# A change to a kernel

A Trainium2 kernel in raw Bass. Each change is traced through the code before it is run; then its result is given, and at the end why.

## The inputs

From the reference program:

~~~python
kernel_name = 'mk_seq_postln_d1_jaxref_r4_444ed0'
_drawn_inputs = setup_inputs
def setup_inputs(seed: int=0):
    np.random.seed(seed)
    _w = jnp.asarray
    def _L0_attn_setup():
        import jax, jax.numpy as jnp
        import numpy as np
        STAGES = 3
        CAUSAL = True
        def sine_positional_encoding(T, D, dtype=jnp.float32):
            pos = jnp.arange(T, dtype=dtype)[:, None]
            i = jnp.arange(D)[None, :]
            angle = pos / jnp.power(jnp.asarray(10000.0, dtype), (2 * (i // 2)).astype(dtype) / D)
            return jnp.where(i % 2 == 0, jnp.sin(angle), jnp.cos(angle))
        key = jax.random.key(seed)
        kX, kWp, kbp, kWf, kbf = jax.random.split(key, 5)
        B, T, D = (4, 1024, 256)
        X = jax.random.normal(kX, (B, T, D), dtype=jnp.float32)
        Wp = jax.random.normal(kWp, (D, (STAGES + 1) * D), dtype=jnp.float32) / np.sqrt(D)
        bp = jnp.zeros(((STAGES + 1) * D,), dtype=jnp.float32)
        Wf = jax.random.normal(kWf, (D, STAGES * D), dtype=jnp.float32) / np.sqrt(D)
        bf = jnp.zeros((STAGES * D,), dtype=jnp.float32)
        return {'X': X, 'Wp': Wp, 'bp': bp, 'Wf': Wf, 'bf': bf}
    _L0_attn_in = _L0_attn_setup()
    def _L0_ffn_setup():
        import jax, jax.numpy as jnp
        import numpy as np
        DIM = 256
        HIDDEN = 768
        SCALE = 1.0 / 127.0
        def _dequant(w_int, dtype):
            return w_int.astype(dtype) * jnp.asarray(SCALE, dtype)
        key = jax.random.key(seed)
        k_x, k_g, k_u, k_d = jax.random.split(key, 4)
        x = jax.random.normal(k_x, (4, 512, DIM), dtype=jnp.float32)
        w_gate = jax.random.randint(k_g, (HIDDEN, DIM), -127, 128, dtype=jnp.int32)
        w_up = jax.random.randint(k_u, (HIDDEN, DIM), -127, 128, dtype=jnp.int32)
        w_down = jax.random.randint(k_d, (DIM, HIDDEN), -127, 128, dtype=jnp.int32)
        return {'x': x, 'w_gate': w_gate, 'w_up': w_up, 'w_down': w_down}
    _L0_ffn_in = _L0_ffn_setup()
    _d = {'L0_attn_X': _L0_attn_in['X'], 'L0_attn_Wp': _L0_attn_in['Wp'], 'L0_attn_bp': _L0_attn_in['bp'], 'L0_attn_Wf': _L0_attn_in['Wf'], 'L0_attn_bf': _L0_attn_in['bf'], 'L0_ffn_w_gate': _L0_ffn_in['w_gate'], 'L0_ffn_w_up': _L0_ffn_in['w_up'], 'L0_ffn_w_down': _L0_ffn_in['w_down']}
    _x0 = _d['L0_attn_X']
    _d['L0_attn_X'] = jax.random.normal(jax.random.fold_in(jax.random.key(seed), 1), (4, 2048, 256), dtype=_x0.dtype)
    del _x0
    return _d
def setup_inputs(seed=0):
    import zlib
    import numpy as np
    out = dict(_drawn_inputs(seed))
    spreads = {'L0_attn_bp': (0.0, 0.1), 'L0_attn_bf': (0.0, 0.1)}
    factors = {}
    for name, (base, spread) in spreads.items():
        noise = np.random.default_rng([zlib.crc32(name.encode()), seed]).standard_normal(out[name].shape)
        drawn = base * np.exp(spread * noise) if base else spread * noise
        out[name] = jnp.asarray(drawn.astype(out[name].dtype))
    for name, factor in factors.items():
        out[name] = (out[name] * factor).astype(out[name].dtype)
    return out
~~~

## The kernel

This version passes the check below. Parts that the changes do not touch are left out, as marked.

~~~python
from contextlib import ExitStack
import numpy as np
import concourse.bass as bass
from concourse import mybir
F32 = mybir.dt.float32
F16 = mybir.dt.float16
I32 = mybir.dt.int32
F32R = mybir.dt.float32r
ALU = mybir.AluOpType
ACT = mybir.ActivationFunctionType
P = 128
NB, T, D = 4, 2048, 256
NS = 3
NA = T // P
NG, CG = 4, 64
W = NB * CG
KEEP = 47
NF = P // 2
NU = NS * NG
NE = NA - 1
NQ, CQ = 8, 8
QW = CQ * NB
NSUB, CS = 4, 16
TSLOT = 3
XTS = 3
XSS = 4
PBK = 4
KT = D // P
NL = 2 * P
HID = 768
HM = HID // P
NTOK = NB * P
NSEG = 8
EPS = 1e-5
XS = 2.0 ** 10
HS = 2.0 ** -2
QS = 1.0 / 127.0
def program(nc, XT, X, WP, BP, WF, BFC, BFR, POSR, CM, CB, EF, EI, ONES, IDENT, WGT, WUT, WDT, OUT):
    fscr_ap = nc.dram_tensor("filter_rows", [NS * D, NL * 2], F16).ap()
    gate_ap = nc.dram_tensor("gates", [NS, NA, P, NG * W], F32).ap()
    with ExitStack() as ctx:
        def sb(name, shape, dt=F32, scope=ctx):
            return scope.enter_context(nc.sbuf_tensor(name, shape, dt))
        def sem(name):
            return ctx.enter_context(nc.semaphore(name))
        def turned(i):
            return i % 2
        def taps(m):
            return slice(0, P) if turned(m // 2) else slice(P - 1, NL - 1)
        bank = [ctx.enter_context(nc.psum_tensor(f"bank{i}", [P, 512], F32)) for i in range(8)]
        y = sb("y", [P, NG, NA, W])
        ones = sb("ones", [P, P])
# ... lines 53 to 59 left out
        rs = sb("rs", [P, 2, NB])
# ... lines 61 to 70 left out
            zz = sb("zz", [P, NB, D], F32, ffn)
            oo = sb("oo", [P, 2, NB, D], F32, ffn)
        ef = sb("ef", [P, NA, 2, P], F16)
        ei = sb("ei", [P, 2, T])
        wfx = sb("wfx", [P, NU, 2, CG])
        bfr = sb("bfr", [P, NS * D])
        prod = sb("prod", [P, 3, 2, W])
        xt = sb("xt", [P, XTS, KT, NB, P])
        with ExitStack() as ffn:
            ident = sb("ident", [P, P], F32, ffn)
            wi = sb("wi", [P, 2, HID], I32, ffn)
            xr = sb("xr", [P, 2, NB, D], F32, ffn)
            wq = sb("wq", [P, 3, 2 * HID], F16, ffn)
            xh = sb("xh", [P, 2, KT, NTOK], F16, ffn)
            xl = sb("xl", [P, 2, KT, NTOK], F16, ffn)
            x1 = sb("x1", [P, 2, NB, D], F32, ffn)
            x1n = sb("x1n", [P, 3, NB, D], F32, ffn)
        xs = sb("xs", [P, XSS, 2, KT, P], F32R)
        bp = sb("bp", [P, (NS + 1) * D])
        posr = sb("posr", [P, 2, 2, P])
        bfc = sb("bfc", [P, NS * D // P])
        cb = sb("cb", [P, 4])
        cm = sb("cm", [P, 2, 2, P])
        wf = sb("wf", [P, 2, NS * D])
        spare = sb("spare", [P, 512])
        yh0 = sb("yh0", [P, NA, W], F16)
        yl0 = sb("yl0", [P, NA, W], F16)
# ... lines 98 to 100 left out
        with nc.sbuf_tensor("wps", [P, 2, KT, (NS + 1) * D], F32R) as wps:
# ... lines 102 to 105 left out
        wg = wq[:, 0].rearrange("p (k h) -> p k h", k=KT)
        wu = wq[:, 1].rearrange("p (k h) -> p k h", k=KT)
        wd = wq[:, 2].rearrange("p (k h) -> p k h", k=HM)
        wp = toep[:, 0].rearrange("p c l -> p (c l)").bitcast(F32).rearrange("p (k e) -> p k e", k=KT)
        st = toep[:, 1:3].rearrange("p u c l -> p (u c l)").bitcast(F32).rearrange("p (n s g w) -> p n s g w", n=2, s=2, g=NG)
        frow = yl0[:].rearrange("p a w -> p (a w)")[:, 0:NS * D // P * NL * 2].rearrange("p (m l h) -> p m l h", h=2, l=NL)
        ftmp = yh1[:].rearrange("p a w -> p (a w)").bitcast(F32)[:, 0:NS * D]
        b_state, b_out, b_y, b_norm = bank[1], bank[4:6], bank[6], bank[7]
        b_proj = bank[2:6]
        b_t, b_g, b_u, b_d = (bank[0], bank[6]), (bank[7], bank[2]), (bank[3], bank[1]), (bank[4], bank[5])
        s_wf = sem("s_wf")
        wp_in = sem("wp_in")
        bp_in = sem("bp_in")
        s_tab = sem("s_tab")
        s_ones = sem("s_ones")
        s_cm = sem("s_cm")
        c_done = sem("c_done")
        f_done = sem("f_done")
        f_zero = sem("f_zero")
# ... lines 125 to 146 left out
        yh_ready = sem("yh_ready")
        yl_ready = sem("yl_ready")
        toep_done = sem("toep_done")
        toep_out = sem("toep_out")
        st_done = sem("st_done")
        mult_done = sem("mult_done")
        r_done = sem("r_done")
        z_done = sem("z_done")
        gated = sem("gated")
        id_in = sem("id_in")
        w_in = [sem(f"w_in{k}") for k in range(2)]
        w_cast = sem("w_cast")
        xr_in = [sem(f"xr_in{k}") for k in range(2)]
        x1_ready = sem("x1_ready")
        stats = sem("stats")
        mean_ready = sem("mean_ready")
        var_ready = sem("var_ready")
        neg_ready = sem("neg_ready")
        root_ready = sem("root_ready")
        rstd = sem("rstd")
        const_ready = sem("const_ready")
        x1n_ready = sem("x1n_ready")
        tr_done = sem("tr_done")
        xh_ready = sem("xh_ready")
        xl_ready = sem("xl_ready")
        g_done = sem("g_done")
        u_done = sem("u_done")
        sg_ready = sem("sg_ready")
        hf_ready = sem("hf_ready")
        hh_ready = sem("hh_ready")
        hl_ready = sem("hl_ready")
        d_done = sem("d_done")
# ... lines 179 to 184 left out
        NT = NA * NB
        c_bank = (bank[6], bank[7], bank[1])
        def scale(u):
            return scl[:, u % 3:u % 3 + 1].bitcast(F32)
        def unscale(u):
            return iscl[:, u % 3:u % 3 + 1].bitcast(F32)
        def slot(s):
            return (s - NSUB) % TSLOT
        def b_toep(u, q):
            return bank[2] if u and q % 2 else bank[0]
        def loads(s):
            return 16 * ((s - NSUB - 1) // TSLOT + 1)
        def staged(m):
            return 16 * (m // 2 + 1)
        def add_x(eng, k):
            eng.tensor_tensor(x1[:, k % 2].rearrange("p b (g c) -> p b g c", g=NG),
                              y[:, :, k, :].rearrange("p g (c b) -> p b g c", b=NB),
                              xr[:, k % 2].rearrange("p b (g c) -> p b g c", g=NG), ALU.add).then_inc(x1_ready, 1)
        def count1(k):
            return 3 if k == 0 else k * 2 + 2
        def count2(k):
            return k * 2 + 3 if k + 2 < NA else NA + k
        with nc.Block() as block:
            @block.sync
            def _(sp):
                def load_x(m):
                    sp.dma_start(xt[:, m % XTS], XT[:, :, m % NA]).then_inc(xt_in[m % XTS], 16)
                def load_filter(s):
                    u, j = s // NSUB, s % NSUB
                    i, g = u // NG, u % NG
                    src = bass.AP(tensor=fscr_ap.tensor, offset=(i * D + g * CG + j * CS) * (2 * NL),
                                  ap=[[2, P], [2 * NL, CS], [1, 2 * P]])
                    sp.dma_start(toep[:, slot(s)], src).then_inc(toep_in[slot(s)], 16)
                def load_piece(q):
                    src = bass.AP(tensor=fscr_ap.tensor, offset=q * CQ * (2 * NL), ap=[[2, P], [2 * NL, CQ], [1, 2 * P]])
                    sp.dma_start(toep[:, 0, q % 2 * CQ:(q % 2 + 1) * CQ], src).then_inc(piece_in[q % 2], 16)
                def load_gate(u, q):
                    sp.dma_start(gate[:, 4 * q:4 * q + 4], gate_ap[u // NG, 4 * q:4 * q + 4, :, u % NG * W:(u % NG + 1) * W]
                                 .rearrange("a p w -> p a w")).then_inc(gate_in[q], 16)
                def load_rows(k):
                    sp.dma_start(xr[:, k % 2], xview[:, k]).then_inc(xr_in[k % 2], 16)
                def load_weights(e):
                    sp.dma_start(wi[:, e % 2].rearrange("p (k h) -> p k h", k=w_src[e].shape[1]), w_src[e]).then_inc(
                        w_in[e % 2], 16)
# ... lines 229 to 235 left out
                for m in range(2 * NA):
# ... lines 237 to 253 left out
                    if p == 1 and a in (12, 14):
                        sp.wait_ge(toep_done, NQ - 1 + (a - 12) // 2)
                        load_piece(NQ + (a - 12) // 2)
                    sp.wait_ge(proj_used, NB * (m + 1))
# ... lines 258 to 268 left out
                sp.wait_ge(g_out[1], NA // 2 * 48)
                load_filter(NSUB + 2)
                load_gate(0, 3)
                for u in range(NU):
                    if u == NU - 2:
                        load_rows(0)
                        load_weights(0)
                        load_weights(1)
                        load_rows(1)
                        sp.dma_start(ident[:], IDENT).then_inc(id_in, 16)
                    for j in range(4):
                        s = NSUB * (u + 1) + j
                        if s + TSLOT < NU * NSUB:
                            sp.wait_ge(toep_done, 2 * s + 2)
                            load_filter(s + TSLOT)
                        if u < NU - 1:
                            if u < NU - NG:
                                sp.wait_ge(sq_done, NG * NSEG + u * NSEG + 2 * j + 2)
                            else:
                                sp.wait_ge(gated, u * NA + 4 * j + 4)
                            load_gate(u + 1, j)
                def store(k):
                    sp.wait_ge(oo_ready, k * NB + NB + 1)
                    sp.dma_start(oview[:, k], oo[:, k % 2]).then_inc(out_done[k % 2], 16)
                for e in range(2, 6):
                    sp.wait_ge(w_cast, e - 1)
                    load_weights(e)
                for k in range(3):
                    sp.wait_ge(x1_ready, k + 1)
                    load_rows(k + 2)
                for k in range(NA):
                    if k + 5 < NA:
                        sp.wait_ge(x1_ready, k + 4)
                        load_rows(k + 5)
                    store(k)
                sp.wait_ge(out_done[0], NA // 2 * 16)
                sp.wait_ge(out_done[1], NA // 2 * 16)
            @block.tensor
            def _(pe):
                def project(n):
                    p = n // NT
                    pe.wait_ge(x_lo, n + 1)
                    if n >= PBK:
                        pe.wait_ge(proj_used, n - PBK + 1)
                    for k in range(KT):
                        if n == 0:
                            pe.wait_ge(wp_lo, k + 1)
                        for q, (hx, hw) in enumerate(((0, 0), (0, 1), (1, 0))):
                            mm = pe.matmul(b_proj[n % PBK][:, :], xs[:, n % XSS, hx, k, :],
                                           wps[:, hw, k, p * 512:(p + 1) * 512],
                                           start=(k == 0 and q == 0), stop=(k == KT - 1 and q == 2))
                    mm.then_inc(proj_done, 1)
                def state(u, k):
                    n = u * NE + k
                    e0 = k if turned(u // NG) else NA - 1 - k
                    if k == 0:
                        pe.wait_ge(yl_ready, NQ * (u + 1))
                    if n >= 1:
                        pe.wait_ge(mult_done, n)
                    for q, (e, v) in enumerate(((0, yh), (0, yl), (1, yh))):
                        mm = pe.matmul(b_state[:, 0:W], ef[:, e0, e, :], v[u % 2][:, k, :],
                                       start=(k == 0 and q == 0), stop=(k == NE - 1 and q == 2), skip_group_check=True)
                    mm.then_inc(st_done, 1)
                def toeplitz(u, q, part):
                    m = u * NQ + q
                    s = u * NSUB + q // 2
                    if part == 0:
# ... lines 336 to 342 left out
                        if m >= 1:
                            pe.wait_ge(toep_out, m if m <= NQ else m - 1)
                    for c in range(part * CQ // 2, (part + 1) * CQ // 2):
                        lag = toep[:, slot(s) if u else 0, q % 2 * CQ + c, :].rearrange("p (t h) -> p h t", h=2)
# ... lines 347 to 351 left out
                    if part == 1:
                        mm.then_inc(toep_done, 1)
                def norm(u):
                    pe.wait_ge(sq_done, NG * NSEG if u < NG else NG * NSEG + (u - NG + 1) * NSEG)
                    pe.matmul(b_norm[:, 0:NSEG], ones[:], nrm[:, u % NG, :],
                              start=True, stop=True).then_inc(norm_done, 1)
                def readout(u, a):
                    n = u * NE + a - 1
                    e0 = NA - 1 - a if turned(u // NG) else a
                    if n >= 2:
                        pe.wait_ge(z_done, n - 1)
                    pe.wait_ge(mult_done, n + 1)
                    for h in range(2):
                        mm = pe.matmul(b_out[n % 2][:, 0:W], ei[:, h, e0 * P:(e0 + 1) * P], prod[:, n % 3, h, :],
                                       start=(h == 0), stop=(h == 1))
                    mm.then_inc(r_done, 1)
                def transposes(k):
                    pe.wait_ge(x1n_ready, k * NB + NB)
                    if k >= 1:
                        pe.wait_ge(xl_ready, k * KT)
                    for t in range(KT):
                        for b in range(NB):
                            mm = pe.transpose(b_t[t][:, b * P:(b + 1) * P], x1n[:, k % 3, b, t * P:(t + 1) * P], ident[:])
                        mm.then_inc(tr_done, 1)
                def ffn_up(k, m, wt, dst):
                    pe.wait_ge(xh_ready, k * KT + KT)
                    pe.wait_ge(xl_ready, k * KT + KT)
                    for t in range(KT):
                        for v in (xh, xl):
                            mm = pe.matmul(dst[:, :], wt[:, t, m * P:(m + 1) * P], v[:, k % 2, t, :],
                                           start=(t == 0 and v is xh), stop=(t == KT - 1 and v is xl))
                    return mm
                def gate_part(k, m):
                    if m >= 2 or k >= 1:
                        pe.wait_ge(sg_ready, k * HM + m - 1)
                    ffn_up(k, m, wg, b_g[m % 2]).then_inc(g_done, 1)
                def up_part(k, m):
                    if m >= 2 or k >= 1:
                        pe.wait_ge(hf_ready, k * HM + m - 1)
                    ffn_up(k, m, wu, b_u[m % 2]).then_inc(u_done, 1)
                def down(k):
                    pe.wait_ge(hh_ready, k * HM + HM)
                    pe.wait_ge(hl_ready, k * HM + HM)
                    pe.wait_ge(zz_ready, k * 2 + 1)
                    for b in range(NB):
                        for m in range(HM):
                            for h in (hh, hl):
                                mm = pe.matmul(b_d[b // 2][:, (b % 2) * D:(b % 2 + 1) * D],
                                               h[:, k % 2, m, b * P:(b + 1) * P], wd[:, m, :],
                                               start=(m == 0 and h is hh), stop=(m == HM - 1 and h is hl))
                        if b % 2:
                            mm.then_inc(d_done, 1)
                for n in range(NT):
                    project(n)
# ... lines 406 to 435 left out
                for u in range(NU + 1):
                    for k in range(NA):
# ... lines 438 to 440 left out
                            toeplitz(u, NQ - 1, 1)
                        if u + 1 < NU:
                            if k % 2:
                                toeplitz(u + 1, k // 2, 0)
                            elif k:
                                toeplitz(u + 1, k // 2 - 1, 1)
                        if k == 1 and u + 2 < NU:
                            pe.wait_ge(norm_sum, u + 2)
                            norm(u + 2)
                        if k == 11 and u == NU - 1:
                            pe.wait_ge(id_in, 16)
                            pe.wait_ge(toep_out, NU * NQ)
                            transposes(0)
                        if k == 14 and u == NU - 1:
                            pe.wait_ge(w_cast, 6)
                            pe.wait_ge(norm_sum, NU)
                            gate_part(0, 0)
                        if k >= 2 and u < NU:
                            readout(u, k - 1)
                        if k == NA - 1 and u == NU - 1:
                            up_part(0, 0)
                            gate_part(0, 1)
                            pe.wait_ge(mult_done, NU * NE)
                            up_part(0, 1)
                        if k == 0 and u >= 1:
                            readout(u - 1, NA - 1)
                for k in range(NA):
                    for m in range(HM):
                        if m >= 2 or k >= 1:
                            gate_part(k, m)
                            up_part(k, m)
                        if m == 1:
                            if k + 1 < NA:
                                transposes(k + 1)
                            if k >= 1:
                                if k == 1:
                                    pe.wait_ge(z_done, NU * NE)
                                down(k - 1)
                down(NA - 1)
            @block.scalar
            def _(act):
                def split(n):
                    m, b = n // NB, n % NB
                    if b == 0:
                        act.wait_ge(xt_in[m % XTS], (m // XTS + 1) * 16)
                    if n >= XSS:
                        act.wait_ge(proj_done, n - XSS + 1)
                    src = xt[:, m % XTS][:, :, b, ::-1] if n < NT else xt[:, m % XTS][:, :, b, :]
                    nc.scalar.activation(xs[:, n % XSS, 0], src, ACT.Copy).then_inc(x_hi, 1)
                def weights(ks, cols):
                    nc.scalar.activation(wps[:, 0, ks, cols], wp[:, ks, cols], ACT.Copy).then_inc(wp_hi, 1)
                def first_squares(s):
                    act.wait_ge(proj_used, NB * (2 * s + 2))
                    for g in range(NG):
                        if NG * s + g:
                            act.wait_ge(sq_done, NG * s + g)
                        nc.scalar.activation(junk, y[:, g, 2 * s:2 * s + 2, :], ACT.Square,
                                             accum_out=nrm[:, g, s:s + 1]).then_inc(sq_done, 1)
                def high(u, q):
                    if q == 0:
                        act.wait_ge(scale_ready, u + 1)
                        if u >= 2:
                            act.wait_ge(st_done, (u - 1) * NE)
                    if u * NQ + q >= 1:
                        act.wait_ge(yl_ready, u * NQ + q)
                    cols = slice(q * QW, (q + 1) * QW)
                    nc.scalar.activation(b_y[:, :].rearrange("p (a w) -> p a w", w=QW), y[:, u % NG, :, cols], ACT.Copy,
                                         scale=scale(u)).then_inc(ys_ready, 1)
                    nc.scalar.activation(yh[u % 2][:, :, cols], y[:, u % NG, :, cols], ACT.Copy,
                                         scale=scale(u)).then_inc(yh_ready, 1)
                def evacuate(u, q):
                    m = u * NQ + q
                    act.wait_ge(toep_done, m + 1)
                    nc.scalar.activation(
                        y[:, u % NG, :, q * QW:(q + 1) * QW].rearrange("p a (c b) -> p c a b", b=NB),
                        b_toep(u, q)[:, :].rearrange("p (c a b) -> p c a b", c=CQ, b=NB), ACT.Copy,
                        scale=unscale(u)).then_inc(toep_out, 1)
                def square(u, s):
                    act.wait_ge(gated, u * NA + 2 * s + 2)
                    nc.scalar.activation(gate[:, 2 * s:2 * s + 2], y[:, u % NG, 2 * s:2 * s + 2], ACT.Square,
                                         accum_out=nrm[:, u % NG, s:s + 1]).then_inc(sq_done, 1)
                def cast(e):
                    act.wait_ge(w_in[e % 2], (e // 2 + 1) * 16)
                    nc.scalar.activation(wq[:, e // 2, e % 2 * HID:(e % 2 + 1) * HID], wi[:, e % 2], ACT.Copy).then_inc(
                        w_cast, 1)
                def split_x(k):
                    act.wait_ge(tr_done, k * KT + KT)
                    for t in range(KT):
                        nc.scalar.activation(xh[:, k % 2, t, :], b_t[t][:, :], ACT.Copy, scale=XS).then_inc(xh_ready, 1)
                def silu(k, m):
                    act.wait_ge(g_done, k * HM + m + 1)
                    if m >= 3 or k >= 1:
                        act.wait_ge(hf_ready, k * HM + m - 2)
                    nc.scalar.activation(sg[:, m % 3, :], b_g[m % 2][:, :], ACT.Silu, scale=QS / XS).then_inc(sg_ready, 1)
                def high_h(k, m):
                    act.wait_ge(hf_ready, k * HM + m + 1)
                    nc.scalar.activation(hh[:, k % 2, m, :], hf[:, m % 3, :], ACT.Copy).then_inc(hh_ready, 1)
                def normalise(dst, src, slot, b, done):
                    nc.scalar.activation(dst[:, b, :], src[:, b, :], ACT.Identity, bias=nb[:, slot, b:b + 1],
                                         scale=rs[:, slot, b:b + 1]).then_inc(done, 1)
                def norm1(k, parts):
                    act.wait_ge(rstd, k + 1 if k < 2 else count1(k - 2))
                    for b in parts:
                        normalise(x1n[:, k % 3], x1[:, k % 2], 0, b, x1n_ready)
                def norm2(k):
                    if k >= 2:
                        act.wait_ge(out_done[k % 2], k // 2 * 16)
                    act.wait_ge(rstd, count2(k + 1))
                    for b in range(NB):
                        normalise(oo[:, k % 2], zz, 1, b, oo_ready)
                act.dma_start(wp[:, :, 0:512], WP[:, :, 0:512]).then_inc(wp_in, 16)
                act.dma_start(bp[:], BP.partition_broadcast(P)).then_inc(bp_in, 16)
                for n in range(NT):
                    split(n)
# ... lines 555 to 606 left out
                        if u == NU - 1:
                            if 1 <= k <= 6:
                                cast(k - 1)
                            if k == 9:
                                norm1(0, range(NB))
                            if k == 11:
                                split_x(0)
                            if k == 13:
                                norm1(1, range(NB))
                for k in range(NA):
                    silu(k, 0)
                    silu(k, 1)
                    high_h(k, 0)
                    if k + 1 < NA:
                        split_x(k + 1)
                    high_h(k, 1)
                    silu(k, 2)
                    if k + 2 < NA and k >= 1:
                        act.wait_ge(zz_ready, k * 2 + 1)
                    for m in range(3, HM):
                        silu(k, m)
                        high_h(k, m - 1)
                        if m < HM - 1 and k + 2 < NA:
                            norm1(k + 2, range(2 * m - 6, 2 * m - 4))
                    high_h(k, HM - 1)
                    if k >= 1:
                        norm2(k - 1)
                norm2(NA - 1)
            @block.vector
            def _(dve):
                def weights(ks, cols, count):
                    dve.wait_ge(wp_hi, count)
                    nc.vector.tensor_tensor(wps[:, 1, ks, cols], wp[:, ks, cols], wps[:, 0, ks, cols].bitcast(F32),
                                            ALU.subtract).then_inc(wp_lo, 1)
                def collect(n):
                    p, m, b = n // NT, n // NB, n % NB
                    s, a = m % 2, m % NA
                    src = b_proj[n % PBK]
                    if b == 0 and m >= 2:
                        dve.wait_ge(g_out[s], staged(m - 2) if m - 2 < NA else NA // 2 * 16 + ((m - 2 - NA) // 2 + 1) * 32)
                    dve.wait_ge(proj_done, n + 1)
                    if p == 0:
# ... lines 649 to 652 left out
                        nc.vector.tensor_tensor(
                            st[:, s, 0].rearrange("p g (c b) -> p (g c) b", b=NB)[:, :, b],
                            src[:, D:2 * D], bp[:, D:2 * D], ALU.add).then_inc(proj_used, 1)
                    else:
                        nc.vector.tensor_tensor(
                            st[:, s].rearrange("p s g (c b) -> p (s g c) b", b=NB)[:, :, b],
                            src[:, :], bp[:, 2 * D:4 * D], ALU.add).then_inc(proj_used, 1)
                def factors(u):
                    dve.wait_ge(norm_done, u + 1)
# ... lines 662 to 672 left out
                def multiply(u, k):
                    n = u * NE + k
                    dve.wait_ge(st_done, n + 1)
                    if n >= 3:
                        dve.wait_ge(r_done, n - 2)
                    nc.vector.tensor_tensor(
                        prod[:, n % 3].rearrange("p r (c b) -> p r c b", b=NB),
                        b_state[:, 0:W].rearrange("p (c b) -> p c b", b=NB).unsqueeze(1).broadcast_to([P, 2, CG, NB]),
                        wfx[:, u].unsqueeze(3).broadcast_to([P, 2, CG, NB]), ALU.mult).then_inc(mult_done, 1)
                def coefficients(i):
                    dve.wait_ge(c_done, i + 1)
                    if i == 0:
                        dve.wait_ge(s_cm, 48)
                    for r in range(2):
                        sign = r == 1 and turned(i)
                        nc.vector.scalar_tensor_tensor(
                            out=wfx[:, i * NG:(i + 1) * NG, r, :],
                            in0=bfr[:, i * D:(i + 1) * D].rearrange("p (g c) -> p g c", c=CG),
                            scalar=cb[:, 2 * turned(i) + r:2 * turned(i) + r + 1],
                            in1=c_bank[i][:, r * D:(r + 1) * D].rearrange("p (g c) -> p g c", c=CG),
                            op0=ALU.mult, op1=ALU.subtract if sign else ALU.add).then_inc(wfx_ready, 1)
                def gather(u, a):
                    n = u * NE + a - 1
                    if a == 1:
                        dve.wait_ge(toep_out, NQ * (u + 1))
                    dve.wait_ge(r_done, n + 1)
                    nc.vector.scalar_tensor_tensor(
                        out=y[:, u % NG, a, :], in0=b_out[n % 2][:, 0:W], scalar=unscale(u),
                        in1=y[:, u % NG, a, :], op0=ALU.mult, op1=ALU.add).then_inc(z_done, 1)
                def low(u, q):
                    dve.wait_ge(yh_ready, u * NQ + q + 1)
                    cols = slice(q * QW, (q + 1) * QW)
                    dve.wait_ge(ys_ready, u * NQ + q + 1)
                    nc.vector.tensor_tensor(
                        yl[u % 2][:, :, cols], b_y[:, :].rearrange("p (a w) -> p a w", w=QW),
                        yh[u % 2][:, :, cols], ALU.subtract).then_inc(yl_ready, 1)
                def row_stats(src, slot, count):
                    for b in range(NB):
                        last = nc.vector.bn_stats(bst[:, slot, b, :], src[:, b, :])
                    last.then_inc(stats, 1)
                    dve.wait_ge(stats, count)
                    if count >= 2:
                        dve.wait_ge(rstd, count - 1 if count < 5 or count >= 2 * NA - 2 else count - 2)
                    nc.vector.memset(tick[:, 0:1], 0.0)
                    for b in range(NB):
                        last = nc.vector.bn_aggr(mv[:, slot, b, :], bst[:, slot, b, :])
                    last.then_inc(mean_ready, 1)
                def stats1(k, count):
                    dve.wait_ge(x1_ready, k + 1)
                    row_stats(x1[:, k % 2], 0, count)
                def low_x(k):
                    for t in range(KT):
                        dve.wait_ge(xh_ready, k * KT + t + 1)
                        nc.vector.scalar_tensor_tensor(out=xl[:, k % 2, t, :], in0=b_t[t][:, :], scalar=XS,
                                                       in1=xh[:, k % 2, t, :], op0=ALU.mult,
                                                       op1=ALU.subtract).then_inc(xl_ready, 1)
                def product(k, m):
                    dve.wait_ge(u_done, k * HM + m + 1)
                    dve.wait_ge(sg_ready, k * HM + m + 1)
                    if m >= 3 or k >= 1:
                        dve.wait_ge(hl_ready, k * HM + m - 2)
                    nc.vector.scalar_tensor_tensor(out=hf[:, m % 3, :], in0=b_u[m % 2][:, :], scalar=HS * QS / XS,
                                                   in1=sg[:, m % 3, :], op0=ALU.mult, op1=ALU.mult).then_inc(hf_ready, 1)
                def sum2(k):
                    dve.wait_ge(oo_ready, k * NB + 1)
                    for h in range(2):
                        dve.wait_ge(d_done, k * 2 + h + 1)
                        nc.vector.scalar_tensor_tensor(
                            out=zz[:, 2 * h:2 * h + 2, :], in0=b_d[h][:, :].rearrange("p (b c) -> p b c", b=2),
                            scalar=QS / HS, in1=x1n[:, k % 3, 2 * h:2 * h + 2, :], op0=ALU.mult,
                            op1=ALU.add).then_inc(zz_ready, 1)
                def stats2(k, count):
                    dve.wait_ge(zz_ready, k * 2 + 2 + 1)
                    row_stats(zz, 1, count)
                nc.vector.memset(minus[:], -1.0)
                nc.vector.memset(epst[:], EPS)
                nc.vector.memset(mhalf[:], -0.5).then_inc(const_ready, 1)
                dve.sem_inc(zz_ready, 1)
                dve.sem_inc(oo_ready, 1)
                for m in range(0, 6, 4):
                    nc.vector.memset(frow[:, m:m + 2, 0:P - 1, :], 0.0)
                    nc.vector.memset(frow[:, m:m + 2, NL - 1:NL, :], 0.0)
                nc.vector.memset(frow[:, 2:4, P:NL, :], 0.0).then_inc(f_zero, 1)
                weights(slice(0, 1), slice(0, 512), 1)
                weights(slice(1, 2), slice(0, 512), 2)
# ... lines 758 to 794 left out
                        if u < NU and k < NE:
                            multiply(u, k)
                        if k % 2 == 0 and u + 1 < NU:
                            low(u + 1, k // 2)
                        if u == NU - 1:
                            if k in (6, 9):
                                stats1((k - 6) // 3, (k - 6) // 3 + 1)
                            if k == 13:
                                low_x(0)
                for k in range(NA):
                    product(k, 0)
                    product(k, 1)
                    if k + 1 < NA:
                        low_x(k + 1)
                    if k + 2 < NA:
                        stats1(k + 2, count1(k))
                    if k >= 1:
                        sum2(k - 1)
                    product(k, 2)
                    product(k, 3)
                    if k >= 1:
                        stats2(k - 1, count2(k))
# ... lines 817 to 821 left out
            def _(pool):
                def apply(u, a):
                    if a == 0:
                        pool.wait_ge(toep_out, NQ * (u + 1))
                    else:
                        pool.wait_ge(z_done, u * NE + a)
                    if a % 4 == 0:
                        pool.wait_ge(gate_in[a // 4], (u + 1) * 16)
                    nc.gpsimd.tensor_tensor(y[:, u % NG, a, :], y[:, u % NG, a, :], gate[:, a, :],
                                            ALU.mult).then_inc(gated, 1)
                def add(k):
                    pool.wait_ge(xr_in[k % 2], (k // 2 + 1) * 16)
                    add_x(nc.gpsimd, k)
                def root(slot, count):
                    pool.wait_ge(mean_ready, count)
                    nc.gpsimd.tensor_tensor(rs[:, slot], mv[:, slot, :, 1], epst[:], ALU.add).then_inc(var_ready, 1)
                    nc.gpsimd.tensor_tensor(nb[:, slot], mv[:, slot, :, 0], minus[:], ALU.mult).then_inc(neg_ready, 1)
                    pool.wait_ge(var_ready, count)
                    nc.gpsimd.tensor_tensor(rs[:, slot], rs[:, slot], mhalf[:], ALU.pow).then_inc(root_ready, 1)
                    pool.wait_ge(root_ready, count)
                    pool.wait_ge(neg_ready, count)
                    nc.gpsimd.tensor_tensor(nb[:, slot], nb[:, slot], rs[:, slot], ALU.mult).then_inc(rstd, 1)
                def low_h(k, m):
                    pool.wait_ge(hh_ready, k * HM + m + 1)
                    nc.gpsimd.tensor_tensor(hl[:, k % 2, m, :], hf[:, m % 3, :], hh[:, k % 2, m, :],
                                            ALU.subtract).then_inc(hl_ready, 1)
                pool.wait_ge(const_ready, 1)
                for n in range(2 * NT):
                    m, b = n // NB, n % NB
                    src = xt[:, m % XTS][:, :, b, ::-1] if n < NT else xt[:, m % XTS][:, :, b, :]
                    pool.wait_ge(x_hi, n + 1)
                    nc.gpsimd.tensor_tensor(xs[:, n % XSS, 1], src, xs[:, n % XSS, 0].bitcast(F32),
                                            ALU.subtract).then_inc(x_lo, 1)
                first_applied = ([], [], [], [0], [1], [2], [3, 4], [5], [6], [7, 8]) + tuple([k - 1] for k in range(10, NA))
                for u in range(NU + 1):
                    for k in range(NA):
                        if k == 0 and u >= 1:
                            apply(u - 1, NA - 1)
                        for a in first_applied[k] if u == 0 else [k - 1]:
                            if u < NU and a >= 0:
                                apply(u, a)
                        if u == NU - 1 and k in (4, 7):
                            pool.wait_ge(gated, u * NA + (k - 4) // 3 + 1)
                            add((k - 4) // 3)
                        if u == NU - 1 and k in (8, 11):
                            root(0, (k - 8) // 3 + 1)
                pool.wait_ge(x1n_ready, NB)
                add(2)
                for k in range(NA):
                    low_h(k, 0)
                    low_h(k, 1)
                    if k + 2 < NA:
                        pool.wait_ge(x1n_ready, k * NB + 2 * NB)
                        root(0, count1(k))
                    if k + 3 < NA:
# ... lines 877 to 879 left out
                    if k >= 1:
                        pool.wait_ge(oo_ready, (k - 1) * NB + 1)
                        root(1, count2(k))
                    low_h(k, 4)
                    low_h(k, 5)
                pool.wait_ge(oo_ready, (NA - 1) * NB + 1)
                root(1, 2 * NA)
def tables():
# ... lines 888 to 912 left out
def kernel(L0_attn_X, L0_attn_Wp, L0_attn_bp, L0_attn_Wf, L0_attn_bf, L0_ffn_w_gate, L0_ffn_w_up, L0_ffn_w_down):
    import concourse.bacc as bacc
    from concourse.bass_utils import run_bass_kernel_spmd
    X = np.asarray(L0_attn_X)
# ... lines 917 to 920 left out
    arrays = {
        "XT": X.reshape(NB, NA, P, KT, P).transpose(4, 3, 1, 0, 2),
        "X": X,
        "WP": np.asarray(L0_attn_Wp)[:, cols].reshape(KT, P, (NS + 1) * D).transpose(1, 0, 2),
        "BP": np.asarray(L0_attn_bp)[cols],
        "WF": np.stack([wf[0::2], wf[1::2]], 1),
        "BFC": bf.reshape(NS * D // P, P).T,
        "BFR": bf,
        "POSR": posr, "CM": cm, "CB": cb, "EF": ef, "EI": ei,
        "ONES": np.ones((P, P), np.float32), "IDENT": np.eye(P, dtype=np.float32),
        "WGT": np.asarray(L0_ffn_w_gate).T.reshape(KT, P, HID).transpose(1, 0, 2),
        "WUT": np.asarray(L0_ffn_w_up).T.reshape(KT, P, HID).transpose(1, 0, 2),
        "WDT": np.asarray(L0_ffn_w_down).T.reshape(HM, P, D).transpose(1, 0, 2),
    }
    nc = bacc.Bacc("TRN2", target_bir_lowering=False, num_devices=1, dynamic_dma_scratch_size=1024)
    ins, args = {}, []
    for name, a in arrays.items():
        ins[f"in_{name}"] = np.ascontiguousarray(a)
        args.append(nc.dram_tensor(f"in_{name}", a.shape, mybir.dt.from_np(a.dtype), kind="ExternalInput").ap())
    args.append(nc.dram_tensor("out_x", [NB, T, D], F32, kind="ExternalOutput").ap())
# ... lines 941 to 944 left out
~~~

## The check

Each version is built for the chip and then run in the instruction-level simulator with its race detector on. The run must end, and the outputs must be finite and agree with the reference within bounds. A version can fail by a data race, a semaphore race, a deadlock, NaN or inf, wrong values, a read of memory that it has not written, or a refusal by the build. The simulator fills memory that was never written with NaN and refuses most reads of bytes that still belong to an earlier tile.

## Change 1, to the kernel above

~~~diff
--- before.py
+++ after.py
@@ -35,7 +35,7 @@
 XS = 2.0 ** 10
 HS = 2.0 ** -2
 QS = 1.0 / 127.0
-def program(nc, XT, X, WP, BP, WF, BFC, BFR, POSR, CM, CB, EF, EI, ONES, IDENT, WGT, WUT, WDT, OUT):
+def program(nc, XT, X, WP, BP, WF, BFC, BFR, POSR, CM, CB, EF, EI, ONES, WGT, WUT, WDT, OUT):
     fscr_ap = nc.dram_tensor("filter_rows", [NS * D, NL * 2], F16).ap()
     gate_ap = nc.dram_tensor("gates", [NS, NA, P, NG * W], F32).ap()
     with ExitStack() as ctx:
@@ -77,14 +77,15 @@
         prod = sb("prod", [P, 3, 2, W])
         xt = sb("xt", [P, XTS, KT, NB, P])
         with ExitStack() as ffn:
-            ident = sb("ident", [P, P], F32, ffn)
             wi = sb("wi", [P, 2, HID], I32, ffn)
             xr = sb("xr", [P, 2, NB, D], F32, ffn)
             wq = sb("wq", [P, 3, 2 * HID], F16, ffn)
-            xh = sb("xh", [P, 2, KT, NTOK], F16, ffn)
-            xl = sb("xl", [P, 2, KT, NTOK], F16, ffn)
+            xh = sb("xh", [P, 2, NB, KT, P], F16, ffn)
+            xl = sb("xl", [P, 2, NB, KT, P], F16, ffn)
             x1 = sb("x1", [P, 2, NB, D], F32, ffn)
             x1n = sb("x1n", [P, 3, NB, D], F32, ffn)
+            xhn = sb("xhn", [P, 2, NB, D], F16, ffn)
+            xln = sb("xln", [P, 2, NB, D], F16, ffn)
         xs = sb("xs", [P, XSS, 2, KT, P], F32R)
         bp = sb("bp", [P, (NS + 1) * D])
         posr = sb("posr", [P, 2, 2, P])
@@ -112,7 +113,7 @@
         ftmp = yh1[:].rearrange("p a w -> p (a w)").bitcast(F32)[:, 0:NS * D]
         b_state, b_out, b_y, b_norm = bank[1], bank[4:6], bank[6], bank[7]
         b_proj = bank[2:6]
-        b_t, b_g, b_u, b_d = (bank[0], bank[6]), (bank[7], bank[2]), (bank[3], bank[1]), (bank[4], bank[5])
+        b_g, b_u, b_d = (bank[7], bank[2]), (bank[3], bank[1]), (bank[4], bank[5])
         s_wf = sem("s_wf")
         wp_in = sem("wp_in")
         bp_in = sem("bp_in")
@@ -153,7 +154,6 @@
         r_done = sem("r_done")
         z_done = sem("z_done")
         gated = sem("gated")
-        id_in = sem("id_in")
         w_in = [sem(f"w_in{k}") for k in range(2)]
         w_cast = sem("w_cast")
         xr_in = [sem(f"xr_in{k}") for k in range(2)]
@@ -166,7 +166,8 @@
         rstd = sem("rstd")
         const_ready = sem("const_ready")
         x1n_ready = sem("x1n_ready")
-        tr_done = sem("tr_done")
+        xh_in = [sem(f"xh_in{k}") for k in range(2)]
+        xl_in = [sem(f"xl_in{k}") for k in range(2)]
         xh_ready = sem("xh_ready")
         xl_ready = sem("xl_ready")
         g_done = sem("g_done")
@@ -275,7 +276,6 @@
                         load_weights(0)
                         load_weights(1)
                         load_rows(1)
-                        sp.dma_start(ident[:], IDENT).then_inc(id_in, 16)
                     for j in range(4):
                         s = NSUB * (u + 1) + j
                         if s + TSLOT < NU * NSUB:
@@ -287,6 +287,11 @@
                             else:
                                 sp.wait_ge(gated, u * NA + 4 * j + 4)
                             load_gate(u + 1, j)
+                def turn(k):
+                    for src, dst, ready, done in ((xhn, xh, xh_ready, xh_in), (xln, xl, xl_ready, xl_in)):
+                        sp.wait_ge(ready, k + 1)
+                        sp.dma_start_transpose(dst[:, k % 2].rearrange("p b t n -> p (b t) n"),
+                                               src[:, k % 2].rearrange("p b c -> p (b c)")).then_inc(done[k % 2], 16)
                 def store(k):
                     sp.wait_ge(oo_ready, k * NB + NB + 1)
                     sp.dma_start(oview[:, k], oo[:, k % 2]).then_inc(out_done[k % 2], 16)
@@ -294,12 +299,20 @@
                     sp.wait_ge(w_cast, e - 1)
                     load_weights(e)
                 for k in range(3):
-                    sp.wait_ge(x1_ready, k + 1)
-                    load_rows(k + 2)
+                    if k < 2:
+                        sp.wait_ge(x1_ready, k + 1)
+                        load_rows(k + 2)
+                        turn(k)
+                    else:
+                        sp.wait_ge(x1_ready, k + 1)
+                        load_rows(k + 2)
                 for k in range(NA):
                     if k + 5 < NA:
                         sp.wait_ge(x1_ready, k + 4)
                         load_rows(k + 5)
+                    if k + 2 < NA:
+                        sp.wait_ge(u_done, (k + 1) * HM)
+                        turn(k + 2)
                     store(k)
                 sp.wait_ge(out_done[0], NA // 2 * 16)
                 sp.wait_ge(out_done[1], NA // 2 * 16)
@@ -365,20 +378,12 @@
                         mm = pe.matmul(b_out[n % 2][:, 0:W], ei[:, h, e0 * P:(e0 + 1) * P], prod[:, n % 3, h, :],
                                        start=(h == 0), stop=(h == 1))
                     mm.then_inc(r_done, 1)
-                def transposes(k):
-                    pe.wait_ge(x1n_ready, k * NB + NB)
-                    if k >= 1:
-                        pe.wait_ge(xl_ready, k * KT)
-                    for t in range(KT):
-                        for b in range(NB):
-                            mm = pe.transpose(b_t[t][:, b * P:(b + 1) * P], x1n[:, k % 3, b, t * P:(t + 1) * P], ident[:])
-                        mm.then_inc(tr_done, 1)
                 def ffn_up(k, m, wt, dst):
-                    pe.wait_ge(xh_ready, k * KT + KT)
-                    pe.wait_ge(xl_ready, k * KT + KT)
+                    pe.wait_ge(xh_in[k % 2], (k // 2 + 1) * 16)
+                    pe.wait_ge(xl_in[k % 2], (k // 2 + 1) * 16)
                     for t in range(KT):
                         for v in (xh, xl):
-                            mm = pe.matmul(dst[:, :], wt[:, t, m * P:(m + 1) * P], v[:, k % 2, t, :],
+                            mm = pe.matmul(dst[:, :], wt[:, t, m * P:(m + 1) * P], v[:, k % 2, :, t, :],
                                            start=(t == 0 and v is xh), stop=(t == KT - 1 and v is xl))
                     return mm
                 def gate_part(k, m):
@@ -447,13 +452,10 @@
                         if k == 1 and u + 2 < NU:
                             pe.wait_ge(norm_sum, u + 2)
                             norm(u + 2)
-                        if k == 11 and u == NU - 1:
-                            pe.wait_ge(id_in, 16)
-                            pe.wait_ge(toep_out, NU * NQ)
-                            transposes(0)
                         if k == 14 and u == NU - 1:
                             pe.wait_ge(w_cast, 6)
                             pe.wait_ge(norm_sum, NU)
+                            pe.wait_ge(toep_out, NU * NQ)
                             gate_part(0, 0)
                         if k >= 2 and u < NU:
                             readout(u, k - 1)
@@ -470,8 +472,6 @@
                             gate_part(k, m)
                             up_part(k, m)
                         if m == 1:
-                            if k + 1 < NA:
-                                transposes(k + 1)
                             if k >= 1:
                                 if k == 1:
                                     pe.wait_ge(z_done, NU * NE)
@@ -524,9 +524,10 @@
                     nc.scalar.activation(wq[:, e // 2, e % 2 * HID:(e % 2 + 1) * HID], wi[:, e % 2], ACT.Copy).then_inc(
                         w_cast, 1)
                 def split_x(k):
-                    act.wait_ge(tr_done, k * KT + KT)
-                    for t in range(KT):
-                        nc.scalar.activation(xh[:, k % 2, t, :], b_t[t][:, :], ACT.Copy, scale=XS).then_inc(xh_ready, 1)
+                    act.wait_ge(x1n_ready, k * NB + NB)
+                    if k >= 2:
+                        act.wait_ge(xh_in[k % 2], k // 2 * 16)
+                    nc.scalar.activation(xhn[:, k % 2], x1n[:, k % 3], ACT.Copy, scale=XS).then_inc(xh_ready, 1)
                 def silu(k, m):
                     act.wait_ge(g_done, k * HM + m + 1)
                     if m >= 3 or k >= 1:
@@ -613,12 +614,11 @@
                                 split_x(0)
                             if k == 13:
                                 norm1(1, range(NB))
+                                split_x(1)
                 for k in range(NA):
                     silu(k, 0)
                     silu(k, 1)
                     high_h(k, 0)
-                    if k + 1 < NA:
-                        split_x(k + 1)
                     high_h(k, 1)
                     silu(k, 2)
                     if k + 2 < NA and k >= 1:
@@ -629,6 +629,8 @@
                         if m < HM - 1 and k + 2 < NA:
                             norm1(k + 2, range(2 * m - 6, 2 * m - 4))
                     high_h(k, HM - 1)
+                    if k + 2 < NA:
+                        split_x(k + 2)
                     if k >= 1:
                         norm2(k - 1)
                 norm2(NA - 1)
@@ -721,11 +723,11 @@
                     dve.wait_ge(x1_ready, k + 1)
                     row_stats(x1[:, k % 2], 0, count)
                 def low_x(k):
-                    for t in range(KT):
-                        dve.wait_ge(xh_ready, k * KT + t + 1)
-                        nc.vector.scalar_tensor_tensor(out=xl[:, k % 2, t, :], in0=b_t[t][:, :], scalar=XS,
-                                                       in1=xh[:, k % 2, t, :], op0=ALU.mult,
-                                                       op1=ALU.subtract).then_inc(xl_ready, 1)
+                    dve.wait_ge(xh_ready, k + 1)
+                    if k >= 2:
+                        dve.wait_ge(xl_in[k % 2], k // 2 * 16)
+                    nc.vector.scalar_tensor_tensor(out=xln[:, k % 2], in0=x1n[:, k % 3], scalar=XS, in1=xhn[:, k % 2],
+                                                   op0=ALU.mult, op1=ALU.subtract).then_inc(xl_ready, 1)
                 def product(k, m):
                     dve.wait_ge(u_done, k * HM + m + 1)
                     dve.wait_ge(sg_ready, k * HM + m + 1)
@@ -801,10 +803,12 @@
                                 stats1((k - 6) // 3, (k - 6) // 3 + 1)
                             if k == 13:
                                 low_x(0)
+                            if k == NA - 1:
+                                low_x(1)
                 for k in range(NA):
                     product(k, 0)
                     product(k, 1)
-                    if k + 1 < NA:
+                    if 1 <= k < NA - 1:
                         low_x(k + 1)
                     if k + 2 < NA:
                         stats1(k + 2, count1(k))
@@ -927,7 +931,7 @@
         "BFC": bf.reshape(NS * D // P, P).T,
         "BFR": bf,
         "POSR": posr, "CM": cm, "CB": cb, "EF": ef, "EI": ei,
-        "ONES": np.ones((P, P), np.float32), "IDENT": np.eye(P, dtype=np.float32),
+        "ONES": np.ones((P, P), np.float32),
         "WGT": np.asarray(L0_ffn_w_gate).T.reshape(KT, P, HID).transpose(1, 0, 2),
         "WUT": np.asarray(L0_ffn_w_up).T.reshape(KT, P, HID).transpose(1, 0, 2),
         "WDT": np.asarray(L0_ffn_w_down).T.reshape(HM, P, D).transpose(1, 0, 2),
~~~

### Trace

1. The diff, in order.
   - `program` loses IDENT, and `arrays` loses it too.
   - `ident` (512 B) goes. `xh` and `xl` become `[P, 2, NB, KT, P]`. `xhn` and `xln` (4096 B each) are appended to the second ffn scope.
   - `b_t`, `id_in` and `tr_done` go. `xh_in[2]` and `xl_in[2]` come.
   - SP gets `turn(k)`: two DMA transposes, for k = 0, 1 before the store loop and k+2 inside it.
   - PE loses `transposes`. `ffn_up` waits on `xh_in`/`xl_in`, and the `toep_out` wait moves to k == 14.
   - ScalarE `split_x` writes `xhn`; `split_x(1)` joins k == 13, and `split_x(k+2)` follows `high_h(k, HM - 1)` in loop k.
   - VectorE `low_x` writes `xln`; `low_x(1)` runs at k == NA-1.

2. Arguments. The signature and the dictionary both drop IDENT between ONES and WGT, so positions agree on the printed lines. Parts of `kernel` are left out.

3. Memory. The second ffn scope now holds, relative to its base: wi 0-6144, xr to 14336, wq to 23552, xh to 27648, xl to 31744, x1 to 39936, x1n to 52224, xhn to 56320, xln to 60416. Over the same base come xs to 8192, bp to 12288, posr to 14336, bfc, cb, cm, wf to about 22568, spare to about 24616, yh0 to about 32808, yl0 to about 41000, then left-out lines 98-100. Do the 8 KiB of new buffers hit something live? The old x1n (40448-52736) already passed yl0's end and was written at u = 11, k = 9, when `yh1` is still read by `state`. So what follows yl0 directly must be dead by then, as the 24576 B `toep` would be, reaching about 65576. That would contain xln. The declarations are not printed, so this remains an inference.

4. If `toep` lies there, is it dead at `split_x(0)`? The last reader is `toeplitz(11, 7, 1)`, early in u = 11. ScalarE's `evacuate(11, 7)` waits `toep_done`, and `split_x(0)` comes later on that queue. `low_x` follows through `xh_ready`. Ordered. The shifted x1 covers yh0 and yl0 bytes; `add(0)` waits `gated` 177, which needs `toep_out` 96, behind `state(10, 14)` on PE. wi and xr end exactly at 14336, inside xs, bp and posr.

5. Transpose layout. The source `xhn[:, k%2]` is [128, 1024], column b*256 + t*128 + p. The destination is [128, 8, 128] with middle index b*2 + t. Hence xh[p, b, t, n] = xhn[n, b, t*128 + p]. The matmul takes `v[:, k % 2, :, t, :]`, 4 x 128 = 512 columns in order b*128 + n, the order `down` slices with `b * P:(b + 1) * P`. The middle index agrees.

6. Legality. The Trainium skill's DMA page requires for a transpose: issue from SP or ACT, SBUF destination, 2-byte dtype, partitions a multiple of 16, and 32-byte alignment. F16, 128 partitions and SP satisfy the first four; slots are 2048 B apart, with the base unseen. Two transposing streams would corrupt each other, but every `turn` issues from SP, one stream.

7. Is `xh` overwritten while read? `turn(2)` waits `u_done` 6, all of block 0; the gate matmuls precede on PE, and matmuls complete in program order. `turn(9)` waits `u_done` 48, end of block 7. `turn(15)` waits 84, end of block 13. Closed for xh and xl.

8. `xhn` reuse looks thinner: `split_x(k)` waits only `xh_in`, yet `low_x(k-2)` also reads that slot. For k = 2, `split_x(2)` follows `high_h(0, 5)`, which needs `hf_ready` 6, thus `u_done`, thus PE's wait on `xl_in[0]` 16, thus `turn(0)` after `xl_ready` 1. So `low_x(0)` has finished. The same chain holds at k = 15 through block 13. `xln` is protected by `xl_in[k % 2] >= k // 2 * 16`.

9. `x1n` reuse: `norm1(3)` writes slot 0 after `zz_ready` 3, both halves of `sum2(0)`; `low_x(0)` and `split_x(0)` are earlier in the chain. `low_x` reads x1n after `xh_ready`, which follows the `x1n_ready` wait.

10. Semaphores. PE waits 16 for block 0 and `turn(2)` comes only after that block. ScalarE's wait on `xh_in` for slot reuse precedes the `xh_ready` that releases the next turn, and VectorE's does likewise. Only one transpose per semaphore is in flight, so a partial sum cannot satisfy a later threshold.

11. Removed waits. The old `transposes(1)` also placed ScalarE's `high_h(0, 1)` after `readout(11, 15)`. Now it needs `hf_ready` 2, from VectorE's `product(0, 1)`, which comes after `gather(11, 15)` and its wait for `r_done` 180, so that readout still comes first. Apart from that, would hh bytes overlay the `ei` or `prod` bytes that it reads? Assuming the order sg, hf, hh, hl, zz, oo, hh[0, 1] sits at 13312-14336, ei columns 1280-1535, blocks 10 and 11. The last readout uses block 15, at 15872-16384 and 24064-24576; its prod slot is 179 % 3 = 2, at 37888-39936. No overlap. m >= 2 parts come after that readout on PE. The declarations of sg, hf, hh and hl are left out, so this rests on their order.

12. PSUM. bank0 and bank6 drop out of the FFN. bank7 waits `norm_sum`; bank2 in `gate_part(0, 1)` follows `toep_out` 96; bank1 follows `mult_done` 180; banks 4 and 5 keep `z_done`. Closed.

13. Deadlock, start. PE at k = 14 needs `turn(0)`, hence `low_x(0)` at VectorE k = 13. `multiply(11, 13)` needs `r_done` 176, the readout at a = 11, already issued at PE k = 12. ScalarE `split_x(0)` needs only norm1(0). SP needs `x1_ready` 1 and casts. `turn(1)` needs `low_x(1)` at k = 15, which waits on ScalarE k = 13. `add(2)` needs `load_rows(2)`, issued before `turn(0)`.

14. Deadlock, middle and end. `turn(2)` needs `xl_ready` 3, from `low_x(2)` after `product(1, 1)`, which needs only block 1's transposes. `turn(3)` follows `store(0)`, needing norm2(0) at the end of ScalarE loop 1, fed by `down(0)` in PE block 1. `turn(15)` follows `store(12)`, needing `down(12)` in block 13. There is no cycle; counts 0..15 match for split, low and turn.

15. Values. `ACT.Copy` with XS and subtraction of the fp16 part from XS*x1n give the former high and low parts, within fp16 range for normalised rows. Weighing: no printed fault appears. The riskiest access is `split_x(k)` over `xhn` while `low_x(k-2)` reads; `pe.wait_ge(xl_in[k % 2], (k // 2 + 1) * 16)` closes it. Residual risk is unseen placement. The forecast is that the version passes.

Verdict before the run: it passes the check (chance of passing: 80 in 100).

### Result

The version failed with a data race.

~~~text
RaceCondition: Single-core race (core 0)
WRITE(rs) without proper synchronization with prior op READ(rs) which is Activation instruction #539, but this WRITE is only synchronized with Activation instructions through #532.
Prior Instruction I-8835 : ACT Activation wait:S[rstd]>=1 out=[dt.float32@x1n_set:[[3072, 128], [1, 256]]] in=[dt.float32@x1_set:[[2048, 128], [1, 256]], dt.float32@nb_set:[[8, 128], [1, 1]], dt.float32@rs_set:[[8, 128], [1, 1]], 0] func=ActivationFunctionType.Identity  update:S[x1n_ready]++1
Current Instruction I-12831 :  PL TensorTensor wait:S[mean_ready]>=2 out=[dt.float32@rs_set:[[8, 128], [1, 4]]] in=[dt.float32@mv_set+1:[[16, 128], [2, 4]], dt.float32@epst_set:[[4, 128], [1, 4]]] op=AluOpType.add  update:S[var_ready]++1
~~~

## Trying a fix

Pool's first write in `root(0, 2)` overwrites `rs[:, 0]` while ScalarE's #539, the first activation of `norm1(0)`, may still read it; Pool is ordered only behind ScalarE #532. `mean_ready` 2 comes from `stats1(1, 2)`, whose `rstd` 1 wait proves that `root(0, 1)` ended, not that `norm1(0)` read its result. Before the change, `apply(11, 10)` waited `z_done` 175, hence `r_done` 175 from `readout(11, 10)`. PE issued that after `transposes(0)`, which waited `x1n_ready` 4. Deleting the `transposes(0)` call cut this chain. `nb[:, 0]` has the same hazard. As long as `root(0, 2)` reuses slot 0, a repair must put all four reads before both writes; one wait before `root(0, 2)` does so. Later slot-0 roots already wait `x1n_ready`, and slot-1 roots wait `oo_ready`.

~~~diff
--- before.py
+++ after.py
@@ -869,4 +869,6 @@
                             add((k - 4) // 3)
                         if u == NU - 1 and k in (8, 11):
+                            if k == 11:
+                                pool.wait_ge(x1n_ready, NB)
                             root(0, (k - 8) // 3 + 1)
                 pool.wait_ge(x1n_ready, NB)
~~~

`x1n_ready` 4 means that all four activations of `norm1(0)` have finished, so neither `rs` nor `nb` is overwritten early. `norm1(0)` needs only `root(0, 1)`, issued at Pool k == 8, so the wait closes no cycle, and Pool formerly waited on the same event through `z_done`. Later increments follow on ScalarE in order. The remaining risk is another ordering that `transposes` supplied, or overlap of `xhn` and `xln` with buffers declared in left-out lines; the printed chains look closed. Chance of passing: 83 in 100.

The patched version passed the check.

The run confirms that the wait closes the reported race and that the build and check pass; the patched version was not run on a chip. The patch cures the fault and keeps the whole change. It gives up only the freedom of Pool to start `root(0, 2)` before `norm1(0)` ends, an overlap that would be wrong. A `pe.wait_ge(x1n_ready, NB)` before `readout(11, 10)` would restore the old chain instead; no run tried it.

## Why change 1 failed

The rule is the message's: a write needs synchronization with the prior read of the same bytes. Until the change, a wait in PE's stream protected `rs` and `nb`, and it reached Pool only through VectorE's `gather`.

The Trainium skill's architecture overview calls unsynchronized access by independent engines a real hazard, so a chip run in which Pool gets ahead could normalise parts of block 0 with block 1's statistics, finished or half computed (not run).

The trace in hindsight. The forecast before the first run was wrong. Step 11 took the removed waits only as far as `high_h(0, 1)`. It never followed `pe.wait_ge(x1n_ready, k * NB + NB)` forward to Pool. Step 9 checked reuse of `x1n`, but no step visited reuse of `rs` and `nb`, which have one slot for all first-norm blocks. Step 15's statement that no printed fault appears is therefore false.

Listing Pool's waits before `root(0, 2)` and asking which of them still depends on `norm1(0)` would have shown it. The printed code even marks the need elsewhere: the main loop puts `pool.wait_ge(x1n_ready, k * NB + 2 * NB)` before `root(0, count1(k))`, while `pool.wait_ge(x1n_ready, NB)` before `add(2)` comes after both early roots. The absence of a cycle argued in steps 13 and 14 holds, and the patched version ran to its end.

To carry over. When a change removes a block from one engine's stream, follow each of its waits forward through the later increments of that engine to every other engine, and recheck reused small buffers such as `rs` and `nb` that were ordered only by that chain.
